# Merged value loads and a re-ordered output-store pipeline in the attention phase

A Trainium2 kernel in raw Bass, reviewed for correctness before it was run.

## The reference

~~~python
import numpy as np
import jax
import jax.numpy as jnp
def _softmax(x, axis=-1):
    return jax.nn.softmax(x, axis=axis)
def _gelu(x):
    return jax.nn.gelu(x, approximate=True)
def _silu(x):
    return jax.nn.silu(x)
def _sigmoid(x):
    return jax.nn.sigmoid(x)
def _layernorm(x, axis=-1, eps=1e-05):
    m = jnp.mean(x, axis=axis, keepdims=True)
    v = jnp.var(x, axis=axis, keepdims=True)
    return (x - m) / jnp.sqrt(v + eps)
def _scatter_add(tgt, idx, src, axis=0):
    return tgt.at[idx].add(src)
def _segment_sum(src, seg, n):
    return jax.ops.segment_sum(src, seg, n)
kernel_name = 'mk_cond_resid_d4_seqx_r8_9d44f3'
def setup_inputs(seed: int=0):
    np.random.seed(seed)
    _w = jnp.asarray
    def _rec_inputs():
        import jax
        import jax.numpy as jnp
        _rk = jax.random.key(seed)
        x = 0.5 + 0.2887 * jax.random.normal(jax.random.fold_in(_rk, 1), (16, 128, 128), jnp.float32)
        _lenS = 128 - jax.random.randint(jax.random.fold_in(_rk, 7), (16,), 0, max(1, 128 // 4) + 1, jnp.int32)
        _lenS2 = 128 - jax.random.randint(jax.random.fold_in(_rk, 8), (16,), 0, max(1, 128 // 4) + 1, jnp.int32)
        condB_zX = jax.random.uniform(jax.random.fold_in(_rk, 11), (16,), jnp.float32, 0.0, 0.983423)
        condB_zY = jax.random.uniform(jax.random.fold_in(_rk, 12), (16,), jnp.float32, 0.0, 0.979075)
        condB_zR = jax.random.uniform(jax.random.fold_in(_rk, 13), (16,), jnp.float32, 0.0, 0.9968)
        fside_Bx8_0 = jax.random.uniform(jax.random.fold_in(_rk, 14), (16, 8), jnp.float32, 0.0, 0.556406)
        condB_sharedgateprob = jax.random.uniform(jax.random.fold_in(_rk, 15), (16,), jnp.float32, 0.0, 0.794948)
        itok_B_0_3 = jax.random.randint(jax.random.fold_in(_rk, 16), (16,), 0, 4, jnp.int32)
        fside_BxSxS_0 = 4.13588e-05 + 0.999923 * jax.random.normal(jax.random.fold_in(_rk, 17), (16, 128, 128), jnp.float32)
        itok_B_18_1004 = jax.random.randint(jax.random.fold_in(_rk, 18), (16,), 18, 1005, jnp.int32)
        return (x, condB_zX, condB_zY, condB_zR, fside_Bx8_0, condB_sharedgateprob, itok_B_0_3, fside_BxSxS_0, itok_B_18_1004)
    x, condB_zX, condB_zY, condB_zR, fside_Bx8_0, condB_sharedgateprob, itok_B_0_3, fside_BxSxS_0, itok_B_18_1004 = _rec_inputs()
    def _L0_cond_setup():
        import jax, jax.numpy as jnp
        import numpy as np
        key = jax.random.key(seed)
        k1, k2, k3, k4 = jax.random.split(key, 4)
        B, H, W = (64, 128, 128)
        return {'y': jax.random.uniform(k1, (B, H, W), dtype=jnp.float32), 'zX': jax.random.uniform(k2, (B, 1), dtype=jnp.float32), 'zY': jax.random.uniform(k3, (B, 1), dtype=jnp.float32), 'zR': jax.random.uniform(k4, (B, 1), dtype=jnp.float32), 'dx': 1, 'dy': 1}
    _L0_cond_all = _L0_cond_setup()
    _L0_cond_in = {k: v for k, v in _L0_cond_all.items() if k in ()}
    del _L0_cond_all
    def _L1_cond_setup():
        import jax, jax.numpy as jnp
        import numpy as np
        E, B, S, D, F = (8, 2, 128, 128, 512)
        key = jax.random.key(seed)
        ks = jax.random.split(key, 9)
        sc_d = 1.0 / np.sqrt(D)
        sc_f = 1.0 / np.sqrt(F)
        hidden_states = jax.random.normal(ks[0], (B, S, D), dtype=jnp.float32)
        gating_probs = jax.nn.softmax(jax.random.normal(ks[1], (B, E), dtype=jnp.float32), axis=-1)
        shared_gate_prob = jax.nn.sigmoid(jax.random.normal(ks[2], (B, 1), dtype=jnp.float32))
        Wg = jax.random.normal(ks[3], (E, D, F), dtype=jnp.float32) * sc_d
        Wu = jax.random.normal(ks[4], (E, D, F), dtype=jnp.float32) * sc_d
        Wd = jax.random.normal(ks[5], (E, F, D), dtype=jnp.float32) * sc_f
        Sg = jax.random.normal(ks[6], (D, F), dtype=jnp.float32) * sc_d
        Su = jax.random.normal(ks[7], (D, F), dtype=jnp.float32) * sc_d
        Sd = jax.random.normal(ks[8], (F, D), dtype=jnp.float32) * sc_f
        return {'hidden_states': hidden_states, 'gating_probs': gating_probs, 'shared_gate_prob': shared_gate_prob, 'Wg': Wg, 'Wu': Wu, 'Wd': Wd, 'Sg': Sg, 'Su': Su, 'Sd': Sd}
    _L1_cond_all = _L1_cond_setup()
    _L1_cond_in = {k: v for k, v in _L1_cond_all.items() if k in ('Wg', 'Wu', 'Wd', 'Sg', 'Su', 'Sd')}
    del _L1_cond_all
    def _L2_cond_setup():
        import jax, jax.numpy as jnp
        import numpy as np
        D = 128
        RANK = 16
        ALPHA = 16.0
        SCALING = ALPHA / RANK
        N_LANG = 4
        B, S = (32, 256)
        key = jax.random.key(seed)
        k1, k2, k3, k4, k5 = jax.random.split(key, 5)
        x = jax.random.normal(k1, (B, S, D), dtype=jnp.float32)
        language_ids = jax.random.randint(k2, (B,), 0, N_LANG, dtype=jnp.int32)
        lora_A = jax.random.normal(k3, (N_LANG, RANK, D), dtype=jnp.float32) * 0.02
        lora_B = jax.random.normal(k4, (N_LANG, D, RANK), dtype=jnp.float32) * 0.02
        lang_embed = jax.random.normal(k5, (N_LANG, D), dtype=jnp.float32) * 0.02
        return {'x': x, 'language_ids': language_ids, 'lora_A': lora_A, 'lora_B': lora_B, 'lang_embed': lang_embed}
    _L2_cond_all = _L2_cond_setup()
    _L2_cond_in = {k: v for k, v in _L2_cond_all.items() if k in ('lora_A', 'lora_B', 'lang_embed')}
    del _L2_cond_all
    def _L3_cond_setup():
        import jax, jax.numpy as jnp
        import numpy as np
        B, L1, L2, DIN, DOUT, H = (8, 128, 128, 128, 128, 16)
        DH = DOUT // H
        SCALE = 1.0 / np.sqrt(DH).astype(np.float32)
        key = jax.random.key(seed)
        ks = jax.random.split(key, 13)
        s = 0.02
        return {'seq1': jax.random.normal(ks[0], (B, L1, DIN), jnp.float32), 'seq2': jax.random.normal(ks[1], (B, L2, DIN), jnp.float32), 'seq_len1': jax.random.randint(ks[2], (B,), 1, L1 + 1, jnp.int32), 'Wq': jax.random.normal(ks[3], (DIN, DOUT), jnp.float32) * s, 'bq': jnp.zeros((DOUT,), jnp.float32), 'Wk': jax.random.normal(ks[4], (DIN, DOUT), jnp.float32) * s, 'bk': jnp.zeros((DOUT,), jnp.float32), 'Wv': jax.random.normal(ks[5], (DIN, DOUT), jnp.float32) * s, 'bv': jnp.zeros((DOUT,), jnp.float32), 'Wo': jax.random.normal(ks[6], (DOUT, DOUT), jnp.float32) * s, 'bo': jnp.zeros((DOUT,), jnp.float32), 'b_prev': jax.random.normal(ks[7], (1, 1, DIN), jnp.float32) * s, 'b_self': jax.random.normal(ks[8], (1, 1, DIN), jnp.float32) * s}
    _L3_cond_all = _L3_cond_setup()
    _L3_cond_in = {k: v for k, v in _L3_cond_all.items() if k in ('Wq', 'bq', 'Wk', 'bk', 'Wv', 'bv', 'Wo', 'bo', 'b_prev', 'b_self')}
    del _L3_cond_all
    return {'x': x, 'condB_zX': condB_zX, 'condB_zY': condB_zY, 'condB_zR': condB_zR, 'fside_Bx8_0': fside_Bx8_0, 'condB_sharedgateprob': condB_sharedgateprob, 'itok_B_0_3': itok_B_0_3, 'fside_BxSxS_0': fside_BxSxS_0, 'itok_B_18_1004': itok_B_18_1004, 'L1_cond_Wg': _L1_cond_in['Wg'], 'L1_cond_Wu': _L1_cond_in['Wu'], 'L1_cond_Wd': _L1_cond_in['Wd'], 'L1_cond_Sg': _L1_cond_in['Sg'], 'L1_cond_Su': _L1_cond_in['Su'], 'L1_cond_Sd': _L1_cond_in['Sd'], 'L2_cond_lora_A': _L2_cond_in['lora_A'], 'L2_cond_lora_B': _L2_cond_in['lora_B'], 'L2_cond_lang_embed': _L2_cond_in['lang_embed'], 'L3_cond_Wq': _L3_cond_in['Wq'], 'L3_cond_bq': _L3_cond_in['bq'], 'L3_cond_Wk': _L3_cond_in['Wk'], 'L3_cond_bk': _L3_cond_in['bk'], 'L3_cond_Wv': _L3_cond_in['Wv'], 'L3_cond_bv': _L3_cond_in['bv'], 'L3_cond_Wo': _L3_cond_in['Wo'], 'L3_cond_bo': _L3_cond_in['bo'], 'L3_cond_b_prev': _L3_cond_in['b_prev'], 'L3_cond_b_self': _L3_cond_in['b_self']}
def reference(x, condB_zX, condB_zY, condB_zR, fside_Bx8_0, condB_sharedgateprob, itok_B_0_3, fside_BxSxS_0, itok_B_18_1004, L1_cond_Wg, L1_cond_Wu, L1_cond_Wd, L1_cond_Sg, L1_cond_Su, L1_cond_Sd, L2_cond_lora_A, L2_cond_lora_B, L2_cond_lang_embed, L3_cond_Wq, L3_cond_bq, L3_cond_Wk, L3_cond_bk, L3_cond_Wv, L3_cond_bv, L3_cond_Wo, L3_cond_bo, L3_cond_b_prev, L3_cond_b_self):
    import jax
    import jax.numpy as jnp
    def _L0_cond_ref(y, zX, zY, zR, dx, dy):
        import jax, jax.numpy as jnp
        import numpy as np
        yp_x = jnp.pad(y, ((0, 0), (0, 0), (1, 1)), mode='reflect')
        lap_x = (yp_x[:, :, :-2] - 2.0 * y + yp_x[:, :, 2:]) / (dx * dx)
        yp_y = jnp.pad(y, ((0, 0), (1, 1), (0, 0)), mode='reflect')
        lap_y = (yp_y[:, :-2, :] - 2.0 * y + yp_y[:, 2:, :]) / (dy * dy)
        du_dt = zX[:, :, None] * lap_x + zY[:, :, None] * lap_y + zR[:, :, None] * y * (1.0 - y)
        return du_dt
    def _L1_cond_ref(hidden_states, gating_probs, shared_gate_prob, Wg, Wu, Wd, Sg, Su, Sd):
        import jax, jax.numpy as jnp
        import numpy as np
        E, B, S, D, F = (8, 2, 128, 128, 512)
        h = hidden_states
        g = jnp.einsum('bsd,edf->ebsf', h, Wg)
        u = jnp.einsum('bsd,edf->ebsf', h, Wu)
        expert_outs = jnp.einsum('ebsf,efd->ebsd', jax.nn.silu(g) * u, Wd)
        expert_output = jnp.einsum('be,ebsd->bsd', gating_probs, expert_outs)
        shared = jnp.einsum('bsf,fd->bsd', jax.nn.silu(h @ Sg) * (h @ Su), Sd)
        sg = shared_gate_prob[:, :, None]
        return (1.0 - sg) * expert_output + sg * shared
    def _L2_cond_ref(x, language_ids, lora_A, lora_B, lang_embed):
        import jax, jax.numpy as jnp
        import numpy as np
        D = 128
        RANK = 16
        ALPHA = 16.0
        SCALING = ALPHA / RANK
        N_LANG = 4
        B, S = (32, 256)
        A = lora_A[language_ids]
        Bm = lora_B[language_ids]
        emb = lang_embed[language_ids]
        t = jnp.einsum('bsd,brd->bsr', x, A)
        lora_out = jnp.einsum('bsr,bdr->bsd', t, Bm) * SCALING
        return lora_out + emb[:, None, :]
    def _L3_cond_ref(seq1, seq2, seq_len1, Wq, bq, Wk, bk, Wv, bv, Wo, bo, b_prev, b_self):
        import jax, jax.numpy as jnp
        import numpy as np
        B, L1, L2, DIN, DOUT, H = (8, 128, 128, 128, 128, 16)
        DH = DOUT // H
        SCALE = 1.0 / np.sqrt(DH).astype(np.float32)
        b, l1, _ = seq1.shape
        l2 = seq2.shape[1]
        query = seq2 + b_self
        key = jnp.concatenate([seq1 + b_prev, seq2 + b_self], 1)
        value = jnp.concatenate([seq1, seq2], 1)
        q = (query @ Wq + bq).reshape(b, l2, H, DH).transpose(0, 2, 1, 3)
        k = (key @ Wk + bk).reshape(b, l1 + l2, H, DH).transpose(0, 2, 1, 3)
        v = (value @ Wv + bv).reshape(b, l1 + l2, H, DH).transpose(0, 2, 1, 3)
        score_prev = jnp.einsum('bhqd,bhkd->bhqk', q, k[:, :, :l1]) * SCALE
        score_self = (q * k[:, :, l1:]).sum(-1, keepdims=True) * SCALE
        mask = jnp.arange(l1)[None, :] < seq_len1[:, None]
        score_prev = jnp.where(mask[:, None, None, :], score_prev, -jnp.inf)
        score = jnp.concatenate([score_prev, score_self], -1)
        weights = jax.nn.softmax(score, axis=-1)
        attn = jnp.einsum('bhqk,bhkd->bhqd', weights[..., :-1], v[:, :, :l1])
        attn = attn + weights[..., -1:] * v[:, :, l1:]
        attn = attn.transpose(0, 2, 1, 3).reshape(b, l2, H * DH)
        return attn @ Wo + bo
    x = x + _L0_cond_ref(x, condB_zX[:, None], condB_zY[:, None], condB_zR[:, None], 1, 1)
    x = x + _L1_cond_ref(x, fside_Bx8_0, condB_sharedgateprob[:, None], L1_cond_Wg, L1_cond_Wu, L1_cond_Wd, L1_cond_Sg, L1_cond_Su, L1_cond_Sd)
    x = x + _L2_cond_ref(x, itok_B_0_3, L2_cond_lora_A, L2_cond_lora_B, L2_cond_lang_embed)
    x = x + _L3_cond_ref(x, fside_BxSxS_0, itok_B_18_1004, L3_cond_Wq, L3_cond_bq, L3_cond_Wk, L3_cond_bk, L3_cond_Wv, L3_cond_bv, L3_cond_Wo, L3_cond_bo, L3_cond_b_prev, L3_cond_b_self)
    return x
_drawn_inputs = setup_inputs
def setup_inputs(seed=0):
    import zlib
    import numpy as np
    out = dict(_drawn_inputs(seed))
    spreads = {'L3_cond_bq': (0.0, 0.8),
     'L3_cond_bk': (0.0, 0.8),
     'L3_cond_bv': (0.0, 0.286),
     'L3_cond_bo': (0.0, 0.1)}
    factors = {'fside_BxSxS_0': 8.0,
     'L2_cond_lora_A': 3.181,
     'L2_cond_lora_B': 3.335,
     'L3_cond_Wq': 8.0,
     'L3_cond_Wk': 8.0,
     'L3_cond_b_prev': 8.0,
     'L3_cond_b_self': 8.0}
    for name, (base, spread) in spreads.items():
        noise = np.random.default_rng([zlib.crc32(name.encode()), seed]).standard_normal(out[name].shape)
        drawn = base * np.exp(spread * noise) if base else spread * noise
        out[name] = jnp.asarray(drawn.astype(out[name].dtype))
    for name, factor in factors.items():
        out[name] = (out[name] * factor).astype(out[name].dtype)
    return out
~~~

## The kernel before

This version passed the check below.

Parts that the change does not touch are left out, as marked.

~~~python
from contextlib import ExitStack
import numpy as np
import concourse.bass as bass
from concourse import mybir
F32 = mybir.dt.float32
F32R = mybir.dt.float32r
I32 = mybir.dt.int32
ACT = mybir.ActivationFunctionType
ALU = mybir.AluOpType
AX_X = mybir.AxisListType.X
B, S, D = 16, 128, 128
E, F = 8, 512
NE = E + 1
FC = F // 128
SLOTS = NE * FC
TB = 4
NT = B // TB
N = TB * S
H, DH = 16, 8
SCALE = float(np.float32(1.0) / np.sqrt(DH).astype(np.float32))
LANGS, RANK = 4, 16
LORA_ROWS = LANGS * RANK
NEG = -1.0e30
GI, GJ = 4, 4
ROW_MASK = 3 * DH * GJ
ROW_MAX = ROW_MASK + 1
Q_SLOTS, K_SLOTS = ((0, 2), 1), ((0, 1), 2)
VW = DH + 1
HALVES = 2
VROW = 32 // HALVES
V_STEP = 128 + VROW
PAIR = 2
NP = B // PAIR
FIRST_AUX = []
# ... lines 35 to 40 left out
FIRST_AUX_SLOT = 4
MIX_AHEAD, SQUARE_AHEAD = 6, 4
AHEAD = 3
LAST_AUX = {(0, 1): 0, (0, 2): 1, (1, 1): 2, (1, 2): 3, (1, 3): 4}
LAST_SPLIT = (0, 3)
EARLY_SCORES = {22 + 4 * b + i: (b, i) for b in range(2) for i in range(4)}
EARLY_TURN = 31
N_FIRST = 1 + len(FIRST_AUX)
LATER_AUX = ["lora_a", "lora_b", "key", "value", "x_natural"]
LATER_SLOT = {3: 0, 5: 1, 9: 2, 11: 3, 13: 4}
ACT_SLOT = {7: 1, 10: 2}
LAST_ROUND = SLOTS - 2
SPLIT_SLOT = 8
def build(nc, a, out):
    with ExitStack() as ctx:
        def sb(name, shape, dt=F32):
            return ctx.enter_context(nc.sbuf_tensor(name, shape, dt))
        def sem(name):
            return ctx.enter_context(nc.semaphore(name))
        def dram(name, shape):
            return nc.dram_tensor(name, shape, F32, kind="Internal").ap()
        q_rows = dram("q_rows", (ROW_MASK, GI, B * S))
        k_rows = dram("k_rows", (ROW_MASK + 1, GI, B * S))
        mask_row = dram("mask_row", (B, S))
        v_prev_d = dram("v_prev_d", (B, S, H * VW))
        v_self_d = dram("v_self_d", (B, S, D))
        x3_d = dram("x3_d", (B, S, D))
        squares = sb("squares", [128, 2, 128])
        ident, lap_t = squares[:, 0], squares[:, 1]
        z_all = sb("z_all", [128, 3, B])
        probs_b = sb("probs_b", [128, B * E])
        shared_b = sb("shared_b", [128, B])
        one_minus = sb("one_minus", [128, B])
        gates = sb("gates", [128, NE, B])
        w_raw4 = sb("w_raw4", [128, 4, D])
        w_qkv_h = sb("w_qkv_h", [128, 3, D], F32R)
        w_qkv_l = sb("w_qkv_l", [128, 3, D], F32R)
        bias_nat = sb("bias_nat", [128, 4, D])
        bias_kp = sb("bias_kp", [128, D])
        cols = sb("cols", [128, 4])
        z_own = sb("z_own", [128, B])
        lora_a_nat = sb("lora_a_nat", [64, D])
        lora_b_nat = sb("lora_b_nat", [128, LANGS, RANK])
        lora_a_t = sb("lora_a_t", [128, 64])
# ... lines 85 to 123 left out
        low_sel = dif_a[0:LORA_ROWS + LANGS]
        v_stage = stage[:, 0:TB * H * VW].rearrange("p (b h w) -> p b h w", b=TB, h=H)
        phase1 = ExitStack()
        def sb1(name, shape, dt=F32):
            return phase1.enter_context(nc.sbuf_tensor(name, shape, dt))
# ... lines 129 to 132 left out
        def sb2(name, shape, dt=F32):
            return phase2.enter_context(nc.sbuf_tensor(name, shape, dt))
        max_key = [sb2(f"max_key{n}", [128, GI, GJ]) for n in range(2)]
        max_all = [sb2(f"max_all{n}", [128, GI, GJ]) for n in range(2)]
        neg_max = [sb2(f"neg_max{n}", [128, 2, H]) for n in range(2)]
        max_rows = [sb2(f"max_rows{n}", [2 * H, S]) for n in range(2)]
        self_arg = [sb2(f"self_arg{n}", [128, H]) for n in range(2)]
        self_exp = [sb2(f"self_exp{n}", [128, H]) for n in range(4)]
        SMALLS = 2 * (GI * GJ + GI * GJ + 2 * H + S + H) + 4 * H
        k_blocks, q_plain, q_blocks, k_plain = [], [], [], []
        for blocks, plain, names in ((k_blocks, q_plain, ("k_blocks", "q_plain")), (q_blocks, k_plain, ("q_blocks", "k_plain"))):
            for n in range(2):
                blocks.append(sb2(f"{names[0]}{n}", [128, GI, GJ, PAIR * S], F32R))
                plain.append(sb2(f"{names[1]}{n}", [128, GI, PAIR * S], F32R))
        FILLS, end = [], SMALLS
        for blocks, plain in ((k_blocks, q_plain), (q_blocks, k_plain)):
            for n in range(2):
                for tile, constant in ((blocks[n], 0.0), (plain[n], 1.0)):
                    end += int(np.prod(tile.shape[1:]))
                    FILLS.append((tile, constant, -(-end // (2 * 3 * F))))
        probs_t = [sb2(f"probs_t{n}", [128, GJ, S]) for n in range(4)]
        v_prev = [sb2(f"v_prev{n}", [128, PAIR, H, VW]) for n in range(2)]
        v_self = [sb2(f"v_self{n}", [128, PAIR, H, DH]) for n in range(2)]
        x3_nat = [sb2(f"x3_nat{n}", [128, PAIR, D]) for n in range(2)]
        v_blocks = [sb2(f"v_blocks{n}", [128, GI * V_STEP]) for n in range(2)]
        pv_own = [sb2(f"pv_own{n}", [128, HALVES, S]) for n in range(2)]
        v_self_w = [sb2(f"v_self_w{n}", [128, H, DH]) for n in range(2)]
        denom = [sb2(f"denom{n}", [128, H]) for n in range(2)]
        rdenom = [sb2(f"rdenom{n}", [128, H]) for n in range(2)]
        numer = [sb2(f"numer{n}", [128, H, DH]) for n in range(2)]
        attn = [sb2(f"attn{n}", [128, H, DH]) for n in range(2)]
        attn_t = [sb2(f"attn_t{n}", [128, D]) for n in range(2)]
        ctx.enter_context(phase2)
        def bank(name):
            return nc.psum_tensor(name, [128, 512], F32)
        phase1p = ExitStack()
        g_ps = [phase1p.enter_context(bank(f"g_ps{n}")) for n in range(3)]
        u_ps = [phase1p.enter_context(bank(f"u_ps{n}")) for n in range(3)]
        acc_ps = phase1p.enter_context(bank("acc_ps"))
        aux_ps = phase1p.enter_context(bank("aux_ps"))
        phase1p.close()
# ... lines 174 to 232 left out
        N_SMALL = 10
# ... lines 234 to 239 left out
        def part_raw(w):
            t = w_raw[w % 3][:]
            return t.rearrange("p (c d) -> p c d", c=FC) if w % 3 == 2 else t
        def blockwise(t):
            return t.rearrange("b s d -> s b d")
        def aux_of(kind, f, b=0):
# ... lines 246 to 254 left out
        N_ROUNDED = rounded_of("query", NT - 1)
        LAST_STEP = N_FIRST + (NT - 1) * len(LATER_AUX) + 1
        def loaded(b, n, dmas):
            return (b - n) * (4 * dmas) + 16 * dmas * (n // 4 + 1)
        def placed(b, n):
# ... lines 260 to 265 left out
        def _(sp):
# ... lines 267 to 270 left out
            def load_x(f):
                if f:
                    sp.wait_ge(aux_written, aux_of("diffuse", f - 1) + 1)
                sp.dma_start(x_in[:], blockwise(a["x"][TB * f:TB * f + TB])).then_inc(x_loaded, 16)
            def load_side(f):
                if f:
                    sp.wait_ge(aux_written, aux_of("side", f - 1) + 1)
                sp.dma_start(side_in[:], blockwise(a["fside_BxSxS_0"][TB * f:TB * f + TB])).then_inc(side_loaded, 16)
            def store_rows(dst, tok, places):
                of_place = dst[0:ROW_MASK].rearrange("(j s r) i n -> j s (r i) n", j=GJ, s=3)
# ... lines 281 to 284 left out
            def later_stores(t, n):
# ... lines 286 to 290 left out
                sp.wait_ge(aux_drained, n + 5)
                sp.dma_start(blockwise(x3_d[bass.ds(t * TB, TB)]), x3_stage[:]).then_inc(later_stored, 16)
            load_x(0)
            sp.dma_start(squares[:], a["squares"].rearrange("k p s -> p k s")).then_inc(squares_loaded, 16)
# ... lines 295 to 312 left out
            for k in range(SLOTS):
                e, c = divmod(k + AHEAD, FC)
                if e + 1 < NE and c < 3:
                    load_part(3 * (e + 1) + c)
                for step in first_at(k - 1):
                    kind, f, b = step
                    n = aux_of(*step)
                    if kind == "diffuse" and f + 1 < NT:
                        load_x(f + 1)
                    if kind == "query":
                        sp.wait_ge(aux_drained, n + 1)
                        store_rows(q_rows, bass.ds(f * N, N), Q_SLOTS)
                        if f + 1 < NT:
                            load_side(f + 1)
                    if kind == "natural":
                        sp.wait_ge(aux_drained, n + 1)
                        sp.dma_start(v_self_d[TB * f + b], nat[b % 2][:, 2]).then_inc(self_stored[b % 2], 16)
                if k == FIRST_AUX_SLOT:
                    sp.wait_ge(mask_ready, 1)
# ... lines 332 to 336 left out
                later_stores(t - 1, (t - 1) * len(LATER_AUX) + N_FIRST)
            def load_blocks(dst, src, tok, semaphore):
                for j in range(GJ):
                    r = slice(3 * DH * j, 3 * DH * (j + 1))
                    sp.dma_start(dst[r, :, j].bitcast(F32), src[r, :, tok]).then_inc(semaphore, 16)
            def load_first(p, m):
                tok = bass.ds(p * PAIR * S, PAIR * S)
                load_blocks(k_blocks[m % 2], k_rows, tok, first_loaded[m % 2])
                sp.dma_start(k_blocks[m % 2][ROW_MASK:ROW_MASK + 1].rearrange("p i j n -> p (i j) n").bitcast(F32),
                             mask_row.rearrange("b s -> (b s)").unsqueeze(0).unsqueeze(0)[:, :, tok]
                             .to_broadcast([1, H, PAIR * S])).then_inc(first_loaded[m % 2], 16)
                sp.dma_start(q_plain[m % 2][0:ROW_MASK].bitcast(F32), q_rows[:, :, tok]).then_inc(first_loaded[m % 2], 16)
            def load_second(p, m):
                tok = bass.ds(p * PAIR * S, PAIR * S)
                load_blocks(q_blocks[m % 2], q_rows, tok, second_loaded[m % 2])
                sp.dma_start(k_plain[m % 2][0:ROW_MASK + 1].bitcast(F32), k_rows[:, :, tok])\
                    .then_inc(second_loaded[m % 2], 16)
            def load_v(p, m):
                pair = bass.ds(p * PAIR, PAIR)
                sp.dma_start(v_prev[m % 2][:].rearrange("p b h w -> p b (h w)"), blockwise(v_prev_d[pair]))\
                    .then_inc(v_loaded[m % 2], 16)
                sp.dma_start(v_self[m % 2][:].rearrange("p b h w -> p b (h w)"), blockwise(v_self_d[pair]))\
                    .then_inc(v_loaded[m % 2], 16)
            def load_x3(p, m):
                sp.dma_start(x3_nat[m % 2][:], blockwise(x3_d[bass.ds(p * PAIR, PAIR)])).then_inc(x3_loaded[m % 2], 16)
            def store_out(p, m):
                sp.wait_ge(out_ready, p * PAIR + PAIR)
                sp.dma_start(blockwise(out[bass.ds(p * PAIR, PAIR)]), x3_nat[m % 2][:]).then_inc(out_stored[m % 2], 16)
            def step(p, m, first=True, second=True):
                if second:
                    sp.wait_ge(v_placed, p * (2 * PAIR) + 2 * PAIR)
                    sp.wait_ge(self_weighted, p * PAIR + PAIR)
                    load_v(p + 2, m)
                if first:
                    sp.wait_ge(s_written, (p * PAIR + 2 * PAIR) * GI)
                    load_first(p + 3, m + 1)
                if second:
                    sp.wait_ge(st_written, (p * PAIR + PAIR) * GI)
                    load_second(p + 2, m)
                store_out(p, m)
                if second:
                    sp.wait_ge(out_stored[m % 2], (p - m) * 8 + 16)
                    load_x3(p + 2, m)
            sp.wait_ge(rows_stored, 16 * 3 * (2 * NT - 1))
            sp.wait_ge(later_stored, 16 * (1 + 2 * (NT - 1)))
            for m in range(2):
                sp.wait_ge(blocks_filled, 2 * (m + 1))
                load_first(m, m)
            for m in range(2):
                sp.wait_ge(blocks_filled, 2 * (m + 3))
                sp.dma_start(q_blocks[m][ROW_MASK:ROW_MASK + 1].rearrange("p i j n -> p (i j) n").bitcast(F32),
                             k_plain[m][127:128, 0:1].bitcast(F32).to_broadcast([1, H, PAIR * S])).then_inc(ones_placed, 16)
                load_second(m, m)
            for stored in self_stored:
                sp.wait_ge(stored, 16 * B // 2)
            sp.wait_ge(down_done, SLOTS * NT)
            for m in range(2):
                load_v(m, m)
                load_x3(m, m)
            sp.wait_ge(s_written, PAIR * GI)
            load_first(2, 0)
            later_stores(NT - 1, (NT - 1) * len(LATER_AUX) + N_FIRST)
            sp.wait_ge(rows_stored, 16 * 3 * 2 * NT)
            sp.wait_ge(later_stored, 16 * (1 + 2 * NT))
            with sp.Fori(0, NP // 2 - 2) as g:
                for m in range(2):
                    step(g * 2 + m, m)
            for p in range(NP - 4, NP):
                step(p, p % 2, first=p + 3 < NP, second=p + 2 < NP)
            for stored in out_stored:
                sp.wait_ge(stored, 16 * NP // 2)
        @block.tensor
        def _(pe):
            mm, turn = nc.tensor.matmul, nc.tensor.transpose
            def three(dst, w_h, w_l, x_h, x_l, start=True, stop=True):
                mm(dst, w_h, x_h, start=start, stop=False)
                mm(dst, w_h, x_l, start=False, stop=False)
                return mm(dst, w_l, x_h, start=False, stop=stop)
            def diffuse(f):
                pe.wait_ge(dif_ready, f + 1)
                pe.wait_ge(mix_ready, f + 1)
                for b in range(TB):
                    dst = aux_ps[:, b * S:(b + 1) * S]
                    mm(dst, dif_a[:, b], ident, start=True, stop=False)
                    last = mm(dst, x_in[:, b], mix[:, b], start=False, stop=True)
                last.then_inc(aux_written, 1)
            def first_step(kind, f, b):
# ... lines 424 to 427 left out
                elif kind == "bias":
                    pe.wait_ge(cols_spread, 1)
                    mm(aux_ps[:, 0:2 * D], b_cols[:, 0], w_raw4[:, 0:2].rearrange("p k d -> p (k d)"), start=True, stop=True)
                    mm(aux_ps[:, 2 * D:3 * D], b_cols[:, 1], w_raw4[:, 1], start=True, stop=True).then_inc(aux_written, 1)
                elif kind == "setup":
                    turn(aux_ps[:, 0:64], lora_a_nat[:], squares[0:64, 0, 0:64])
# ... lines 434 to 448 left out
            def later_step(m, t):
                pe.wait_ge(aux_drained, t * len(LATER_AUX) + N_FIRST + m)
                kind = LATER_AUX[m]
                if kind == "lora_a":
                    pe.wait_ge(acc_drained, t + 1)
                    last = mm(aux_ps[0:64, :], lora_a_t[:], x1[:, t].rearrange("p b s -> p (b s)"), start=True, stop=True)
                elif kind == "lora_b":
                    last = mm(aux_ps[:], lora_b_t[:], low_sel.rearrange("p b s -> p (b s)"), start=True, stop=True)
                elif kind == "key":
                    pe.wait_ge(in_lo_ready, t + 1)
# ... lines 459 to 469 left out
            def scores(b, n, i, bank=None):
                if i == 0:
                    pe.wait_ge(first_loaded[n // 2 % 2], loaded(b, n, 6))
                wait(pe, max_done, b * GI + i - (1 if bank is None else 0))
                mm((s_ps[i % 2] if bank is None else bank)[:], q_plain[n // 2 % 2][0:ROW_MASK + 1, i, half(n)],
                   k_blocks[n // 2 % 2][0:ROW_MASK + 1, i, :, half(n)], start=True, stop=True).then_inc(s_written, 1)
            def turn_max(b, n):
                pe.wait_ge(max_split, b + 1)
# ... lines 478 to 544 left out
            def scores_t(b, n, i):
                if i == 0:
                    pe.wait_ge(second_loaded[n // 2 % 2], loaded(b, n, 5))
                    pe.wait_ge(max_placed[n % 2], placed(b, n))
                wait(pe, exp_done, b * GI + i - 1)
                mm(st_ps[i % 2][:], k_plain[n // 2 % 2][0:ROW_MAX + 2, i, half(n)],
                   q_blocks[n // 2 % 2][0:ROW_MAX + 2, i, :, half(n)], start=True, stop=True).then_inc(st_written, 1)
            def weigh(b, n, i):
                if i == 0:
# ... lines 554 to 570 left out
            def project(b, n):
                pe.wait_ge(attn_copied, b + 1)
                mm(out_ps[:, 3 * D:4 * D], attn_t[n % 2][:], w_raw4[:, 3], start=True, stop=True).then_inc(out_written, 1)
            def body(b, n, first=False, s_next=True, turn_next=True):
                for i in range(GI):
                    if s_next:
# ... lines 577 to 611 left out
        def _(act):
            activation = nc.scalar.activation
            def small(dst, src, semaphore):
                act.dma_start(dst, src).then_inc(semaphore, 16)
            small(z_all[:].rearrange("p k b -> p (k b)"), vec(a["z"], 128), z_loaded)
            small(probs_b[:], a["fside_Bx8_0"].rearrange("b e -> (b e)").unsqueeze(0).to_broadcast([128, B * E]), gate_loaded)
            small(shared_b[:], vec(a["condB_sharedgateprob"], 128), gate_loaded)
            act.wait_ge(warm_set, 1)
            activation(warm[:, 1:2], warm[:, 0:1], ACT.Silu)
            def split_part(w):
                act.wait_ge(w_loaded[w % 3], 16 * (w // 3 + 1))
                activation(w_hi[:, w // 3, w % 3], w_raw[w % 3][:], ACT.Identity).then_inc(w_hi_done, 1)
            def first_step(kind, f, b):
                n = aux_of(kind, f, b)
                if kind in ("natural", "setup", "bias"):
                    return
                act.wait_ge(aux_written, n + 1)
                if kind == "diffuse":
                    activation(x1_hi[:, f], aux_ps[:], ACT.Identity)
# ... lines 631 to 633 left out
                else:
                    wait(act, rows_stored, 48 * f)
                    activation(rows_hi[:], aux_ps[:], ACT.Identity, bias=cols[:, 0:1]).then_inc(aux_rounded, 1)
            def later_step(m, t):
                n = t * len(LATER_AUX) + N_FIRST + m
                if LATER_AUX[m] == "lora_b":
                    act.wait_ge(aux_drained, n + 1)
                    activation(in_hi[:], x3_t[:].rearrange("p b s -> p (b s)"), ACT.Identity).then_inc(in_rounded, 1)
                elif LATER_AUX[m] == "key":
                    act.wait_ge(aux_written, n + 1)
                    act.wait_ge(rows_stored, t * 48 + 48 * NT)
                    activation(rows_hi[:], aux_ps[:], ACT.Identity, bias=cols[:, 1:2]).then_inc(aux_rounded, 1)
            def silu(t, k):
                wait(act, act_lo_done, t * SLOTS + k - 2)
                act.wait_ge(g_written, t * SLOTS + k + 1)
                activation(act_p[k % 3][:], g_ps[k % 3][:], ACT.Silu).then_inc(silu_done, 1)
            def round_act(t, k):
                wait(act, down_done, t * SLOTS + k - 2)
                act.wait_ge(prod_done, t * SLOTS + k + 1)
                activation(act_hi[k % 3][:], act_p[k % 3][:], ACT.Identity).then_inc(act_hi_done, 1)
            def round_xg(t, e):
                wait(act, u_written, t * SLOTS + (e - 3) * FC + FC)
                act.wait_ge(xg_made, t * NE + e + 1)
                activation(xg_hi[e % 3][:], xg[:].rearrange("p b s -> p (b s)"), ACT.Identity).then_inc(xg_rounded, 1)
            def square(f):
                act.wait_ge(x_loaded, 16 * (f + 1))
                if f:
                    act.wait_ge(dif_ready, f)
                activation(dif_b[:], x_in[:], ACT.Square).then_inc(squared, 1)
            square(0)
# ... lines 664 to 668 left out
            def round_projections():
                act.wait_ge(small_loaded, 16 * N_SMALL)
                activation(w_qkv_h[:, 0], w_raw4[:, 0], ACT.Identity, scale=SCALE).then_inc(proj_hi, 1)
                activation(w_qkv_h[:, 1:3], w_raw4[:, 1:3], ACT.Identity).then_inc(proj_hi, 1)
            for k in range(LAST_ROUND):
                e, c = divmod(k, FC)
                for step in first_at(k - 1):
                    first_step(*step)
                silu(0, k)
                if k:
                    round_act(0, k - 1)
                if e + 1 < NE and c < 3:
                    split_part(3 * (e + 1) + c)
                if e + 1 < NE and c == 2:
                    round_xg(0, e + 1)
                if k == 2:
# ... lines 685 to 688 left out
            def copy_max(b, n):
                act.wait_ge(max_turned, b + 1)
                if n >= 2:
                    act.wait_ge(max_placed[n % 2], placed(b - 2, n - 2))
                activation(max_rows[n % 2][:], max_ps[0:2 * H, 0:S], ACT.Identity).then_inc(max_copied, 1)
            def last_slots(t, rounds_next=True):
                for k in range(LAST_ROUND, SLOTS):
                    silu(t, k)
                    round_act(t, k - 1)
                    if k == LAST_ROUND and rounds_next:
                        round_xg(t + 1, 0)
                    if k == LAST_ROUND and not rounds_next:
                        copy_max(0, 0)
            with act.Fori(1, NT) as t:
                last_slots(t - 1)
                for k in range(LAST_ROUND):
                    e, c = divmod(k, FC)
                    if k in ACT_SLOT:
                        later_step(ACT_SLOT[k], t - 1)
                    silu(t, k)
                    round_act(*((t, k - 1) if k else (t - 1, SLOTS - 1)))
                    if e + 1 < NE and c == 2:
                        round_xg(t, e + 1)
            last_slots(NT - 1, rounds_next=False)
            round_act(NT - 1, SLOTS - 1)
            def exp_self(b, n):
                act.wait_ge(self_arg_ready, b + 1)
                activation(self_exp[n % 4][:], self_arg[n % 2][:], ACT.Exp).then_inc(self_exp_done, 1)
            def exp_scores(b, n, i):
                wait(act, pv_written, (b - 1) * GI + i + 1)
                act.wait_ge(st_written, b * GI + i + 1)
                activation(probs_t[i][:].rearrange("p j s -> p (j s)"), st_ps[i % 2][:], ACT.Exp).then_inc(exp_done, 1)
            def place_values(b, n):
                act.wait_ge(v_loaded[n // 2 % 2], loaded(b, n, 2))
                wait(act, pv_written, (b - 1) * GI)
                for half in range(HALVES):
                    to = v_blocks[n % 2][:, 2 * half * V_STEP:2 * (half + 1) * V_STEP].rearrange("p (c x) -> p c x", c=HALVES)
                    activation(to[:, :, 0:128].rearrange("p c (j y) -> p j c y", j=GJ)[:, :, :, 0:VW],
                               v_prev[n // 2 % 2][:, n % 2, half * H // 2:(half + 1) * H // 2]
                               .rearrange("p (j c) w -> p j c w", j=GJ), ACT.Identity).then_inc(v_placed, 1)
            def take_first(b, n):
                act.wait_ge(pv_written, b * GI + 2)
                for j in range(GJ):
                    rows = slice(32 * j, 32 * j + 32)
                    last = activation(pv_own[n % 2][rows, 0], pv_ps[0][rows, j * S:(j + 1) * S], ACT.Identity)
                last.then_inc(pv_taken[0], 1)
            def copy_attn(b, n):
                act.wait_ge(attn_turned, b + 1)
                activation(attn_t[n % 2][:], out_ps[:, 2 * D:3 * D], ACT.Identity).then_inc(attn_copied, 1)
            def body(b, n, first=False, turn_next=True):
                for i in range(GI):
                    exp_scores(b, n, i)
                    if turn_next and i == 0:
                        copy_max(b + 1, n + 1)
                        exp_self(b + 1, n + 1)
                    if not first and i == 0:
                        take_first(b - 1, n - 1)
                    if turn_next and i == 1:
                        place_values(b + 1, n + 1)
                    if isinstance(b, int) and (b, i) in LAST_AUX:
                        later_step(LAST_AUX[b, i], NT - 1)
                    if not first and i == 3:
                        copy_attn(b - 1, n - 1)
            exp_self(0, 0)
            act.wait_ge(v_zeroed, 2)
            place_values(0, 0)
            body(0, 0, first=True)
            body(1, 1)
            with act.Fori(0, B // TB - 1) as g:
                for n in range(2, TB + 2):
                    body(g * TB + n, n)
            for b in range(B - 2, B):
                body(b, b % TB, turn_next=b + 1 < B)
            take_first(B - 1, B - 1)
            copy_attn(B - 1, B - 1)
        @block.vector
        def _(dve):
            tt, stt, ts = nc.vector.tensor_tensor, nc.vector.scalar_tensor_tensor, nc.vector.tensor_scalar
            steps = [0]
            def chain(ins):
                steps[0] += 1
                ins.then_inc(dve_step, 1)
                dve.wait_ge(dve_step, steps[0])
            def over_s(z):
# ... lines 773 to 839 left out
            def later_step(m, t):
# ... lines 841 to 845 left out
                if kind == "lora_a":
                    nc.vector.tensor_copy(low_sel[LORA_ROWS:], over_s(lang_sel[LORA_ROWS:, bass.ds(t * TB, TB)]))
                    tt(low_sel[0:LORA_ROWS], aux_ps[0:LORA_ROWS].rearrange("p (b s) -> p b s", b=TB),
                       over_s(lang_sel[0:LORA_ROWS, bass.ds(t * TB, TB)]), ALU.mult).then_inc(aux_drained, 1)
                elif kind == "lora_b":
                    tt(flat, x1[:, t].rearrange("p b s -> p (b s)"), aux_ps[:], ALU.add).then_inc(aux_drained, 1)
# ... lines 852 to 967 left out
            def normalise(b, n):
                pv = out_ps[:, 0:H * VROW].rearrange("p (h w) -> p h w", w=VROW)
                dve.wait_ge(pv_turned, b + 1)
                dve.wait_ge(self_exp_done, b + 1)
                tt(denom[n % 2][:], pv[:, :, DH], self_exp[n % 4][:], ALU.add).then_inc(norm_step, 1)
                dve.wait_ge(self_weighted, b + 1)
                tt(numer[n % 2][:], pv[:, :, 0:DH], v_self_w[n % 2][:], ALU.add).then_inc(norm_step, 1)
                dve.wait_ge(norm_step, b * 3 + 2)
                nc.vector.reciprocal(rdenom[n % 2][:], denom[n % 2][:]).then_inc(norm_step, 1)
# ... lines 977 to 979 left out
            def make_out(b, n):
                dve.wait_ge(x3_loaded[n // 2 % 2], loaded(b, n, 1))
                dve.wait_ge(out_written, b + 1)
                x = x3_nat[n // 2 % 2][:, n % 2]
                tt(x, out_ps[:, 3 * D:4 * D], x, ALU.add).then_inc(out_ready, 1)
            def body(b, n, first=False, s_next=True):
                for i in range(GI):
                    if s_next:
# ... lines 988 to 1012 left out
        def _(pool):
# ... lines 1014 to 1016 left out
            def make_mix(f, part):
                z = z_all[:, 1, TB * f:TB * f + TB]
                if part == 0:
                    if f:
                        pool.wait_ge(aux_written, aux_of("diffuse", f - 1) + 1)
                    tt(mix[:], lap_t.unsqueeze(1).to_broadcast([128, TB, S]), over_s(z), ALU.mult).then_inc(mix_step, 1)
                elif part == 1:
                    pool.wait_ge(z_ready, 1)
                    tt(mix_own[:], ident.unsqueeze(1).to_broadcast([128, TB, S]), over_s(z_own[:, TB * f:TB * f + TB]),
                       ALU.mult).then_inc(mix_step, 1)
                else:
                    pool.wait_ge(mix_step, 2 * f + 2)
                    tt(mix[:], mix[:], mix_own[:], ALU.add).then_inc(mix_ready, 1)
            def split_part(w):
                pool.wait_ge(w_hi_done, w + 1)
                tt(w_lo[:, w // 3, w % 3], w_raw[w % 3][:], w_hi[:, w // 3, w % 3].bitcast(F32), ALU.subtract)\
                    .then_inc(w_lo_done, 1)
            def gate_x(t, e):
                wait(pool, xg_ready, t * NE + e)
                tt(xg[:], x1[:, t], over_s(gates[:, e, bass.ds(t * TB, TB)]), ALU.mult).then_inc(xg_made, 1)
            def split_xg(t, e):
                pool.wait_ge(xg_rounded, t * NE + e + 1)
                tt(xg_lo[e % 3][:], xg[:].rearrange("p b s -> p (b s)"), xg_hi[e % 3][:].bitcast(F32), ALU.subtract)\
                    .then_inc(xg_ready, 1)
            def multiply_self(f, b):
                m = TB * f + b
                pool.wait_ge(aux_drained, aux_of("natural", f, b) + 1)
                wait(pool, self_summed, m - 1)
                tt(qk_prod[b % 2][:], nat[b % 2][:, 0], nat[b % 2][:, 1], ALU.mult).then_inc(prod_made, 1)
            pool.wait_ge(squares_loaded, 16)
            pool.wait_ge(z_loaded, 16)
            for part in range(3):
                make_mix(0, part)
            split_part(0)
            split_part(1)
            pool.wait_ge(gates_ready, 2)
            split_part(2)
            pool.wait_ge(aux_drained, 1)
            for k in range(SLOTS):
                e, c = divmod(k, FC)
                if e + 1 < NE and c == 1:
                    gate_x(0, e + 1)
                if e + 1 < NE and c < 3:
                    split_part(3 * (e + 1) + c)
                if e + 1 < NE and c == 2:
                    split_xg(0, e + 1)
                for kind, f, b in first_at(k - 1):
                    if kind == "natural":
                        multiply_self(f, b)
                for part in range(3):
                    for kind, f, b in first_at(k + MIX_AHEAD - part):
                        if kind == "diffuse":
                            make_mix(f, part)
            with pool.Fori(1, NT - 1) as t:
                for e in range(NE):
                    gate_x(t, e)
                    split_xg(t, e)
            for e in range(NE):
                gate_x(NT - 1, e)
                split_xg(NT - 1, e)
                for tile, constant, experts in FILLS:
                    if e == min(experts + 2, NE - 1):
                        pool.wait_ge(down_done, SLOTS * (NT - 1) + experts * FC)
                        nc.gpsimd.memset(tile[:].bitcast(F32), constant).then_inc(blocks_filled, 1)
            def place_max(b, n):
                for c in range(2):
                    pool.dma_start(q_blocks[n // 2 % 2][ROW_MAX + c:ROW_MAX + c + 1, :, :, n % 2 * S:(n % 2 + 1) * S]
                                   .rearrange("p i j s -> p (i j) s").bitcast(F32),
                                   max_rows[n % 2][c * H:(c + 1) * H]).then_inc(max_placed[n % 2], 16)
            def weigh_self(b, n, place_next):
                pool.wait_ge(v_loaded[n // 2 % 2], loaded(b, n, 2))
                wait(pool, attn_done, b - 1)
                pool.wait_ge(self_exp_done, b + 1)
                if place_next:
                    pool.wait_ge(max_copied, b + 2)
                tt(v_self_w[n % 2][:], v_self[n // 2 % 2][:, n % 2], self_exp[n % 4][:].unsqueeze(2).to_broadcast([128, H, DH]),
                   ALU.mult).then_inc(self_weighted, 1)
            def body(b, n, turn_next=True):
                weigh_self(b, n, turn_next)
                if turn_next:
                    place_max(b + 1, n + 1)
            pool.wait_ge(max_copied, 1)
            place_max(0, 0)
            pool.wait_ge(down_done, SLOTS * NT)
            for v in v_blocks:
                nc.gpsimd.memset(v[:], 0.0).then_inc(v_zeroed, 1)
            body(0, 0)
            body(1, 1)
            with pool.Fori(0, B // TB - 1) as g:
                for n in range(2, TB + 2):
                    body(g * TB + n, n)
# ... lines 1108 to 1123 left out
def shape_constants():
# ... lines 1125 to 1130 left out
    return {
        "squares": np.stack([np.eye(128, dtype=np.float32), lap]),
        "lang_of": lang_of,
        "key_pos": np.tile(np.arange(S, dtype=np.float32), (B, 1)),
    }
def laid_out(name, value):
    rows = value.shape[:-1]
    if name in ("L3_cond_Wq", "L3_cond_Wk", "L3_cond_bq", "L3_cond_bk"):
        return np.moveaxis(value.reshape(*rows, GI, GJ, DH), -3, -1).reshape(value.shape)
    if name in ("L3_cond_Wv", "L3_cond_bv"):
        return value.reshape(*rows, HALVES, GI // HALVES, GJ, DH).swapaxes(-3, -2).reshape(value.shape)
# ... lines 1142 to 1144 left out
def kernel(**inputs):
# ... lines 1146 to 1149 left out
    for name, value in {**flat_inputs(inputs), **shape_constants()}.items():
        value = np.ascontiguousarray(value)
        arrays[f"in_{name}"] = value
        args[name] = nc.dram_tensor(f"in_{name}", value.shape, mybir.dt.from_np(value.dtype), kind="ExternalInput").ap()
    out = nc.dram_tensor("out", (B, S, D), F32, kind="ExternalOutput").ap()
# ... lines 1155 to 1158 left out
~~~

## The change

The two DRAM scratch arrays for attention values become one array, `v_d`, so that each pair of batches needs one value load instead of two. The sync engine's per-pair `step` now stores the previous pair's output at its start and reloads that pair's `x3_nat` buffer at its end, so the round trip of the store overlaps the loads in between. The trips are re-based with a peeled `step(0, 0, out=False)`, a loop over `m` in 1 and 2, and a tail shifted by one step. The scalar engine also places the first batch's values after its first exponentials, so it no longer waits for that load up front.

~~~diff
--- before.py
+++ after.py
@@ -61,10 +61,10 @@
             return nc.dram_tensor(name, shape, F32, kind="Internal").ap()
         q_rows = dram("q_rows", (ROW_MASK, GI, B * S))
         k_rows = dram("k_rows", (ROW_MASK + 1, GI, B * S))
         mask_row = dram("mask_row", (B, S))
-        v_prev_d = dram("v_prev_d", (B, S, H * VW))
-        v_self_d = dram("v_self_d", (B, S, D))
+        v_d = dram("v_d", (B, S, H * VW + D))
+        v_prev_d, v_self_d = v_d[:, :, 0:H * VW], v_d[:, :, H * VW:]
         x3_d = dram("x3_d", (B, S, D))
         squares = sb("squares", [128, 2, 128])
         ident, lap_t = squares[:, 0], squares[:, 1]
         z_all = sb("z_all", [128, 3, B])
@@ -150,10 +150,11 @@
                 for tile, constant in ((blocks[n], 0.0), (plain[n], 1.0)):
                     end += int(np.prod(tile.shape[1:]))
                     FILLS.append((tile, constant, -(-end // (2 * 3 * F))))
         probs_t = [sb2(f"probs_t{n}", [128, GJ, S]) for n in range(4)]
-        v_prev = [sb2(f"v_prev{n}", [128, PAIR, H, VW]) for n in range(2)]
-        v_self = [sb2(f"v_self{n}", [128, PAIR, H, DH]) for n in range(2)]
+        v_both = [sb2(f"v_both{n}", [128, PAIR, H * VW + D]) for n in range(2)]
+        v_prev = [v[:, :, 0:H * VW].rearrange("p b (h w) -> p b h w", w=VW) for v in v_both]
+        v_self = [v[:, :, H * VW:].rearrange("p b (h r) -> p b h r", r=DH) for v in v_both]
         x3_nat = [sb2(f"x3_nat{n}", [128, PAIR, D]) for n in range(2)]
         v_blocks = [sb2(f"v_blocks{n}", [128, GI * V_STEP]) for n in range(2)]
         pv_own = [sb2(f"pv_own{n}", [128, HALVES, S]) for n in range(2)]
         v_self_w = [sb2(f"v_self_w{n}", [128, H, DH]) for n in range(2)]
@@ -351,19 +352,17 @@
                 load_blocks(q_blocks[m % 2], q_rows, tok, second_loaded[m % 2])
                 sp.dma_start(k_plain[m % 2][0:ROW_MASK + 1].bitcast(F32), k_rows[:, :, tok])\
                     .then_inc(second_loaded[m % 2], 16)
             def load_v(p, m):
-                pair = bass.ds(p * PAIR, PAIR)
-                sp.dma_start(v_prev[m % 2][:].rearrange("p b h w -> p b (h w)"), blockwise(v_prev_d[pair]))\
-                    .then_inc(v_loaded[m % 2], 16)
-                sp.dma_start(v_self[m % 2][:].rearrange("p b h w -> p b (h w)"), blockwise(v_self_d[pair]))\
-                    .then_inc(v_loaded[m % 2], 16)
+                sp.dma_start(v_both[m % 2][:], blockwise(v_d[bass.ds(p * PAIR, PAIR)])).then_inc(v_loaded[m % 2], 16)
             def load_x3(p, m):
                 sp.dma_start(x3_nat[m % 2][:], blockwise(x3_d[bass.ds(p * PAIR, PAIR)])).then_inc(x3_loaded[m % 2], 16)
             def store_out(p, m):
                 sp.wait_ge(out_ready, p * PAIR + PAIR)
                 sp.dma_start(blockwise(out[bass.ds(p * PAIR, PAIR)]), x3_nat[m % 2][:]).then_inc(out_stored[m % 2], 16)
-            def step(p, m, first=True, second=True):
+            def step(p, m, out=True, first=True, second=True, x3=True):
+                if out:
+                    store_out(p - 1, m + 1)
                 if second:
                     sp.wait_ge(v_placed, p * (2 * PAIR) + 2 * PAIR)
                     sp.wait_ge(self_weighted, p * PAIR + PAIR)
                     load_v(p + 2, m)
@@ -372,12 +371,11 @@
                     load_first(p + 3, m + 1)
                 if second:
                     sp.wait_ge(st_written, (p * PAIR + PAIR) * GI)
                     load_second(p + 2, m)
-                store_out(p, m)
-                if second:
-                    sp.wait_ge(out_stored[m % 2], (p - m) * 8 + 16)
-                    load_x3(p + 2, m)
+                if out and x3:
+                    sp.wait_ge(out_stored[(m + 1) % 2], (p - m) * 8 + 16 * m)
+                    load_x3(p + 1, m + 1)
             sp.wait_ge(rows_stored, 16 * 3 * (2 * NT - 1))
             sp.wait_ge(later_stored, 16 * (1 + 2 * (NT - 1)))
             for m in range(2):
                 sp.wait_ge(blocks_filled, 2 * (m + 1))
@@ -397,13 +395,14 @@
             load_first(2, 0)
             later_stores(NT - 1, (NT - 1) * len(LATER_AUX) + N_FIRST)
             sp.wait_ge(rows_stored, 16 * 3 * 2 * NT)
             sp.wait_ge(later_stored, 16 * (1 + 2 * NT))
+            step(0, 0, out=False)
             with sp.Fori(0, NP // 2 - 2) as g:
-                for m in range(2):
+                for m in range(1, 3):
                     step(g * 2 + m, m)
-            for p in range(NP - 4, NP):
-                step(p, p % 2, first=p + 3 < NP, second=p + 2 < NP)
+            for p in range(NP - 3, NP + 1):
+                step(p, p % 2, first=p + 3 < NP, second=p + 2 < NP, x3=p + 1 < NP)
             for stored in out_stored:
                 sp.wait_ge(stored, 16 * NP // 2)
         @block.tensor
         def _(pe):
@@ -718,9 +717,9 @@
                 wait(act, pv_written, (b - 1) * GI + i + 1)
                 act.wait_ge(st_written, b * GI + i + 1)
                 activation(probs_t[i][:].rearrange("p j s -> p (j s)"), st_ps[i % 2][:], ACT.Exp).then_inc(exp_done, 1)
             def place_values(b, n):
-                act.wait_ge(v_loaded[n // 2 % 2], loaded(b, n, 2))
+                act.wait_ge(v_loaded[n // 2 % 2], loaded(b, n, 1))
                 wait(act, pv_written, (b - 1) * GI)
                 for half in range(HALVES):
                     to = v_blocks[n % 2][:, 2 * half * V_STEP:2 * (half + 1) * V_STEP].rearrange("p (c x) -> p c x", c=HALVES)
                     activation(to[:, :, 0:128].rearrange("p c (j y) -> p j c y", j=GJ)[:, :, :, 0:VW],
@@ -742,17 +741,18 @@
                         copy_max(b + 1, n + 1)
                         exp_self(b + 1, n + 1)
                     if not first and i == 0:
                         take_first(b - 1, n - 1)
+                    if first and i == 0:
+                        act.wait_ge(v_zeroed, 2)
+                        place_values(0, 0)
                     if turn_next and i == 1:
                         place_values(b + 1, n + 1)
                     if isinstance(b, int) and (b, i) in LAST_AUX:
                         later_step(LAST_AUX[b, i], NT - 1)
                     if not first and i == 3:
                         copy_attn(b - 1, n - 1)
             exp_self(0, 0)
-            act.wait_ge(v_zeroed, 2)
-            place_values(0, 0)
             body(0, 0, first=True)
             body(1, 1)
             with act.Fori(0, B // TB - 1) as g:
                 for n in range(2, TB + 2):
@@ -1083,9 +1083,9 @@
                     pool.dma_start(q_blocks[n // 2 % 2][ROW_MAX + c:ROW_MAX + c + 1, :, :, n % 2 * S:(n % 2 + 1) * S]
                                    .rearrange("p i j s -> p (i j) s").bitcast(F32),
                                    max_rows[n % 2][c * H:(c + 1) * H]).then_inc(max_placed[n % 2], 16)
             def weigh_self(b, n, place_next):
-                pool.wait_ge(v_loaded[n // 2 % 2], loaded(b, n, 2))
+                pool.wait_ge(v_loaded[n // 2 % 2], loaded(b, n, 1))
                 wait(pool, attn_done, b - 1)
                 pool.wait_ge(self_exp_done, b + 1)
                 if place_next:
                     pool.wait_ge(max_copied, b + 2)
~~~

## The check

The check is the build for the chip, then a run in the instruction-level simulator with its race detector on. The run must end, and the outputs must be finite and agree with the reference within bounds. The ways it can end:

A. it passes
B. a data race: two accesses to the same memory (SBUF, PSUM or DRAM) that nothing orders, a PSUM bank conflict among them
C. a semaphore race: a wait that different increments can meet, or an increment or clear that is not ordered with a wait and can change what the wait sees
D. deadlock or hang: instructions wait on each other for ever, whether the build finds the cycle, the simulator stops, or the run times out
E. NaN or inf turns up in an output or on the way
F. wrong values: finite, but they differ from the reference by more than the check allows
G. a read of memory that was never written or still holds another tile's data, or an access out of bounds
H. the build refuses the kernel: no space, an operand or instruction that the hardware rules do not allow, or a check of the builder such as low-precision accumulation
I. the chip stops the program with an error

## The review, before the run

**Value buffers.** `v_both` takes the same bytes per partition as the old pair of tiles: 2·(144+128)·4 = 2176. `v_prev` and `v_self` are now disjoint column views of it. The single load in `load_v` overwrites both, and `step` waits on both readers first, with `v_placed` (scalar engine) and `self_weighted` (GpSimd). Safe.

**`v_loaded` counts.** There is now one DMA of 16 per pair. Both visible readers moved to `loaded(b, n, 1)`, which gives 16·(b//4+1). For b=4, n=4 it gives 32, and pair 2 is the second load on semaphore 0. Safe.

**`v_d` in DRAM.** The two kinds of store write disjoint columns. The first `load_v` still follows the `self_stored` waits and `later_stored >= 16 * (1 + 2 * (NT - 1))`, which covers batches 0 to 11. The last chunk is waited for before `step(0, 0, out=False)`. Only a detector that works on bounding boxes could object. The `store_rows` writes into `q_rows` already interleave places in the same way, so this looks safe.

**`place_values(0, 0)` moved.** It now runs after `exp_scores(0, 0, 0)`, `copy_max(1, 1)` and `exp_self(1, 1)`. If the tensor engine issued `weigh(0, 0, 0)` ahead of `turn_max(1, 1)`, this would be a cycle. That order is in omitted lines, so some risk stays open. Any failure here would also be a hang.

**Trip ranges.** NP is 8. Step 0 is peeled, the loop runs g=0,1 with m=1,2 (p=1 to 4), and the tail runs p=5 to 8.
- `load_first(p+3)` ends at pair 7 (p=4).
- `load_v` and `load_second(p+2)` end at pair 7 (p=5).
- `load_x3(p+1)` ends at pair 7 (p=6).
- `store_out(p-1)` covers pairs 0 to 7.

Every pair is covered once. `(m + 1) % 2` also picks the right buffer for m=2.

**`out_stored` wait.** This is the place that deserves the least trust: `sp.wait_ge(out_stored[(m + 1) % 2], (p - m) * 8 + 16 * m)`. The step has just stored pair p-1. That pair is store number (p-1)//2 + 1 on its semaphore, so the right target is 16·((p-1)//2 + 1). A full completion of this store adds 16, the amount in its `then_inc`.
- p=1, m=1: needs 16, formula 0+16 = 16. Right.
- p=5, m=1 (tail): needs 48, formula 32+16 = 48. Right.
- p=6, m=0 (tail): needs 48, formula 48+0 = 48. Right.
- p=2, m=2 (loop): pair 1 is the first store on `out_stored[1]`, so 16 is the most it can hold. The formula gives 0+32 = 32. Wrong.

The expression is right for m equal to 0 or 1, but the loop passes m=2 for even p. There it asks for one store more than has been issued. The missing store on `out_stored[1]` is pair 3, issued by the same sync engine in step 4, after this wait. No other engine increments that semaphore in the code shown.

**What follows.** At step 2 the earlier waits (`out_ready` 4, `v_placed` 12, `self_weighted` 6, `s_written` 32, `st_written` 24) can all be met, because their loads were issued by the prologue and steps 0 and 1. The sync engine then stops at the 32. `load_x3(3, 3)` is never issued, so the vector engine's `make_out(6, …)` waits for ever on `x3_loaded[1]`. The other engines stall behind it.

**Races and numerics before that point.** `load_x3` overwrites `x3_nat` only after the store of that buffer is waited for, so the excessive wait cannot cause a race. The arithmetic is unchanged, and nothing new is read before it is written. The sliced access patterns and the 272-wide DMA look legal to build.

Chances: A 2%, B 2%, C 1%, D 92%, E 0%, F 1%, G 1%, H 1%, I 0%.

Forecast: D.

## The result

The version deadlocked.

~~~text
DeadlockException: Deadlock detected!
simulate(): machine quiescent with 7 timeline(s) still parked — deadlock:
  core 0 I-2552: parked on SemWait { wait: SyncWait { sync_type: semaphore, id: 172, ant_name: Some("pv_taken1"), wait_mode: sem_ge_reg, wait_value: None, wait_reg: Some("PE_tmp_2350") }, receive_overhead_ns: 12 }
  core 0 I-3633: parked on SemWait { wait: SyncWait { sync_type: semaphore, id: 166, ant_name: Some("st_written"), wait_mode: sem_ge_reg, wait_value: None, wait_reg: Some("Activation_tmp_3630") }, receive_overhead_ns: 8 }
  core 0 I-3635: parked on DeviceAcquire { device: Engine { engine: Activation, component: WAIT_STAGE }, role: OTHER, parts: DeviceParts { mask: 65535, mode: 0 } }
  core 0 I-4888: parked on SemWait { wait: SyncWait { sync_type: semaphore, id: 158, ant_name: Some("x3_loaded1"), wait_mode: sem_ge_reg, wait_value: None, wait_reg: Some("DVE_tmp_4743") }, receive_overhead_ns: 11 }
  core 0 I-5469: parked on SemWait { wait: SyncWait { sync_type: semaphore, id: 176, ant_name: Some("attn_done"), wait_mode: sem_ge_reg, wait_value: None, wait_reg: Some("Pool_tmp_5439") }, receive_overhead_ns: 8 }
  core 0 I-5535: parked on SemWait { wait: SyncWait { sync_type: semaphore, id: 182, ant_name: Some("out_stored1"), wait_mode: sem_ge_reg, wait_value: None, wait_reg: Some("SP_tmp_462") }, receive_overhead_ns: 0 }
  core 0 I-5567: parked on DeviceAcquire { device: Engine { engine: Activation, component: WAIT_STAGE }, role: OTHER, parts: DeviceParts { mask: 65535, mode: 0 } }
  Core 0: SP waits for an instruction of its own.
  The program has branches, so an instruction said to be still to come may never run.
  Core 0: SP is stuck at I-5535 (FusedRegOps, just before kernel.py:358): out_stored1 (Sem182) is 16 and must be >= 32. SP I-409 (DMACopy, kernel.py:361) adds 16 on each pass of its loop, and SP is stuck in that loop at I-5535; 2 more instructions would add to it.
  Core 0: DVE is stuck at I-4888 (EventSemaphore, just before kernel.py:984): x3_loaded1 (Sem158) is 16 and must be >= 32. SP I-469 (DMACopy, kernel.py:358) would add 16, but comes 1 instruction after I-5535, where SP is stuck; 1 more instruction would add to it.
  Core 0: PE is stuck at I-2552 (EventSemaphore, just before kernel.py:565): pv_taken1 (Sem172) is 7 and must be >= 8. DVE I-4762 (TensorCopy, kernel.py:966) adds 1 on each pass of its loop, and DVE is stuck in that loop at I-4888; 6 more instructions would add to it.
[cut]
~~~

## The repair

A later version passed the same check. Against the failing version:

~~~diff
--- before.py
+++ after.py
@@ -367,19 +367,19 @@
                     sp.wait_ge(self_weighted, p * PAIR + PAIR)
                     load_v(p + 2, m)
                 if first:
                     sp.wait_ge(s_written, (p * PAIR + 2 * PAIR) * GI)
                     load_first(p + 3, m + 1)
                 if second:
                     sp.wait_ge(st_written, (p * PAIR + PAIR) * GI)
                     load_second(p + 2, m)
                 if out and x3:
-                    sp.wait_ge(out_stored[(m + 1) % 2], (p - m) * 8 + 16 * m)
+                    sp.wait_ge(out_stored[(m + 1) % 2], (p - m) * 8 + 16 * ((m + 1) // 2))
                     load_x3(p + 1, m + 1)
             sp.wait_ge(rows_stored, 16 * 3 * (2 * NT - 1))
             sp.wait_ge(later_stored, 16 * (1 + 2 * (NT - 1)))
             for m in range(2):
                 sp.wait_ge(blocks_filled, 2 * (m + 1))
                 load_first(m, m)
             for m in range(2):
                 sp.wait_ge(blocks_filled, 2 * (m + 3))
                 sp.dma_start(q_blocks[m][ROW_MASK:ROW_MASK + 1].rearrange("p i j n -> p (i j) n").bitcast(F32),
~~~

## Why

**The fault.** `step` stores the previous pair's output at its start. Later in the same step it waits for that store before refilling the buffer:

`sp.wait_ge(out_stored[(m + 1) % 2], (p - m) * 8 + 16 * m)`

Pair p-1 is store number (p-1)//2 + 1 on its semaphore, and each store adds 16. The term `16 * m` matches that for m = 0 and m = 1, the values used by the peeled and tail calls. The loop was re-based to `for m in range(1, 3)`, so it also passes m = 2. There the term is 32, one full store too many.

**The numbers.** At p = 2, m = 2 the index is (2+1) % 2 = 1, and pair 1 is the first store on `out_stored[1]`. The semaphore reaches 16, while the formula asks for 0 + 32 = 32. The tool reports the same pair of values: "out_stored1 (Sem182) is 16 and must be >= 32". In the loop only the m = 2 body waits on that semaphore, and (p - 2)·8 + 32 = 32 gives p = 2. The stop is therefore the first loop pass, g = 0.

**Order of events.** In the sync engine's own code order:
1. In step 2, `store_out(1, 3)` brings `out_stored[1]` to 16.
2. In step 2, the wait for 32 comes next. This is the waiter.
3. After it in step 2 stands `load_x3(3, 3)`.
4. In step 4 comes `store_out(3, 3)`, the next store on that semaphore. This is the holder.

The waiter stands before the holder in one in-order stream, so it can never be met. The tool puts this as "SP waits for an instruction of its own."

The other stops it explains follow from this one. The vector engine needs `x3_loaded1` at 32 and has 16, because that load "comes 1 instruction after I-5535, where SP is stuck". The tensor engine needs a `pv_taken1` increment that the stuck vector engine would make. The scalar engine is parked on `st_written` and GpSimd on `attn_done`. The printed text is cut before it spells those two chains out.

**The repair.** It changes one term to `16 * ((m + 1) // 2)`, which is 0, 16, 16 for m = 0, 1, 2. The targets become:
- p = 1: 0 + 16 = 16, for pair 0.
- p = 2: 0 + 16 = 16, for pair 1.
- p = 3: 16 + 16 = 32, for pair 2.
- p = 4: 16 + 16 = 32, for pair 3.
- p = 5: 32 + 16 = 48, for pair 4.
- p = 6: 48 + 0 = 48, for pair 5.

Each equals 16·((p-1)//2 + 1). Steps 7 and 8 skip the wait, because `x3=p+1 < NP` is false.

This is a cure and does not merely silence the check. The wait still covers exactly the store that reads the buffer `load_x3` is about to overwrite, and no longer covers a later one. It is the only changed line, so the merged `v_d` and `v_both`, the `loaded(b, n, 1)` counts and the moved `place_values(0, 0)` have nothing to do with the failure. The new trip ranges brought m = 2 to the formula but are not wrong in themselves. All of them stand in the version that passed.

**What is not settled.** Whether the reordering gains any time is not shown by these runs.

## On a chip

A chip would hang as well: the missing increment comes only from a DMA that the same in-order instruction stream issues after the wait. This rests on the code and on the hang-debugging page of the Trainium skill, which lists unsatisfiable semaphore waits among the causes of kernel hangs; it was not run on a chip.

## The review in hindsight

The review named the line, the trip and both numbers. The step that decided it was working the `out_stored` target out separately for each kind of call. The values m = 0 and m = 1 come out right, and a check of the tail alone would have accepted the formula. It then took "p=2, m=2 (loop)" and found 16 available against 32 asked.

It also located the missing store "in step 4, after this wait" on the same engine, which turns a wrong count into a certain hang. Its prediction that `make_out(6, …)` would wait on `x3_loaded[1]` matches the tool, which shows that semaphore at 16 against 32.

The review left the moved `place_values(0, 0)` open as a possible cycle. The passing version keeps that move, so the suspicion is closed.

## What to carry to other kernels

When a software-pipelined loop is peeled or re-based, list every value its unrolled index now takes and recompute each semaphore target for each value. A formula exact for 0 and 1 may be wrong for 2, while buffer indices taken modulo 2 stay right and hide it. For a wait on increments that the same engine causes, check that enough of them stand earlier in that engine's own code, since a target one increment too high can stop it for ever.
